# A change to a kernel

A Trainium2 kernel in Tile for eight cores. Each change is traced through the code before it is run; then its result is given, and at the end why.

## The inputs

From the reference program:

~~~python
kernel_name = 'mk_prb_d1_jaxref_r8_8d8976'
~~~

The reference program's inputs, by name, type and shape, before any split over the cores:

~~~text
L0_attn_x: bfloat16 [16, 256, 128]
L0_attn_Wq: bfloat16 [1024, 128]
L0_attn_Wk: bfloat16 [1024, 128]
L0_attn_Wv: bfloat16 [1024, 128]
L0_attn_Wa: bfloat16 [1024, 128]
L0_attn_ba: bfloat16 [1024]
L0_attn_Wb: bfloat16 [16, 128]
L0_attn_bb: bfloat16 [16]
L0_attn_Wg: bfloat16 [16, 128]
L0_attn_bg: bfloat16 [16]
L0_attn_WaR: bfloat16 [1024, 128]
L0_attn_baR: bfloat16 [1024]
L0_attn_Wo: bfloat16 [128, 1024]
L0_attn_ln_w: bfloat16 [128]
L0_attn_ln_b: bfloat16 [128]
L0_ffn_w1_w: bfloat16 [512, 128]
L0_ffn_w1_s: bfloat16 [512]
L0_ffn_w2_w: bfloat16 [512, 128]
L0_ffn_w2_s: bfloat16 [512]
L0_ffn_h1_w: bfloat16 [512, 512]
L0_ffn_h1_s: bfloat16 [512]
L0_ffn_h2_w: bfloat16 [512, 512]
L0_ffn_h2_s: bfloat16 [512]
L0_ffn_w3_w: bfloat16 [128, 512]
L0_ffn_w3_s: bfloat16 [128]
~~~

## The kernel

This version passes the check below.

~~~python
import numpy as np
import ml_dtypes
from contextlib import ExitStack
from concourse import mybir
ACT = mybir.ActivationFunctionType
ALU = mybir.AluOpType
BF = mybir.dt.bfloat16
F32 = mybir.dt.float32
LA_MAX = 220.0
def input_shard_spec():
    return {"L0_attn_x": (("core_a", "core_b", "hbm"), None, None)}
def _consts():
    i = np.arange(128)
    blk = i // 32
    same = (blk[:, None] == blk[None, :])
    tri = same * ((i[:, None] <= i[None, :]).astype(np.float32) - (i[:, None] % 32 <= 15).astype(np.float32))
    mid = ((blk[:, None] == np.arange(4)[None, :]) & (i[:, None] % 32 <= 15)).astype(np.float32)
    mid = np.concatenate([mid, np.zeros((128, 4), np.float32)], 1)
    s = (i % 32)[:, None]
    t = np.arange(32)[None, :]
    d = -(s < t).astype(np.float32)
    p = (s < t).astype(np.float32)
    q = (s <= t).astype(np.float32)
    i32 = (s == t).astype(np.float32)
    seln = np.zeros((128, 8, 32), np.float32)
    selb = np.zeros((128, 8, 128), np.float32)
    for hp in range(8):
        for par in range(2):
            seln[64 * par:64 * par + 64, hp, 2 * hp + par] = 1.0
            for ty in range(3):
                selb[32 * ty + 2 * hp + par, hp, 64 * par:64 * par + 64] = (-0.5, -1.0, -1.0)[ty]
    par = (blk[:, None] % 2 == np.arange(2)[None, :]).astype(np.float32)
    parts = [("par", par), ("ident", np.eye(128, dtype=np.float32)), ("trin", -tri), ("tria", tri), ("mid", mid),
             ("m96", np.concatenate([d, p, q], 1)), ("m64", np.concatenate([d, q], 1)), ("i32", i32),
             ("seln", seln.reshape(128, -1)), ("selb", selb.reshape(128, -1))]
    off, o = {}, 0
    for n, a in parts:
        off[n] = (o, o + a.shape[1])
        o += a.shape[1]
    return np.concatenate([a for _, a in parts], 1), off
def kernel(tc, ins, outs):
    nc = tc.nc
    V, S, G, T = nc.vector, nc.scalar, nc.gpsimd, nc.tensor
    I = {k[3:]: v for k, v in ins.items()}
    out = outs[0]
    with ExitStack() as es:
        c1 = es.enter_context(tc.sbuf_pool(name="c1", bufs=1))
        w2 = es.enter_context(tc.sbuf_pool(name="w2", bufs=2))
        wc = es.enter_context(tc.sbuf_pool(name="wc", bufs=2))
        pg = es.enter_context(tc.psum_pool(name="pg", bufs=8))
        def ps(dt=F32):
            return pg.tile([128, 512 if dt == F32 else 1024], dt, name="ps", tag="ps")
        def mm(o, l, r, start=True, stop=True):
            return T.matmul(o, l, r, start=start, stop=stop, skip_group_check=True)
        def act(o, i, f, **kw):
            return S.activation(o, i, f, **kw)
        def cp(eng, o, i):
            if eng is S:
                S.copy(o, i)
            else:
                V.tensor_copy(out=o, in_=i)
        def tt(o, a, b, op, eng=V):
            eng.tensor_tensor(out=o, in0=a, in1=b, op=op)
        S.preload_act_table_set("natural_log_exp_and_others")
        xt = c1.tile([128, 4, 128], BF, name="xt")
        for hf in range(2):
            nc.sync.dma_start(out=xt[:, 2 * hf:2 * hf + 2, :], in_=I["attn_x"][:, hf * 128:(hf + 1) * 128, :].rearrange("b t d -> t b d"))
        carr, off = _consts()
        ct = nc.inline_tensor(carr.astype(ml_dtypes.bfloat16), name="kconsts")
        cst = c1.tile([128, carr.shape[1]], BF, name="cst")
        nsm = off["trin"][0]
        nc.sync.dma_start(out=cst[:, :nsm], in_=ct[:, :nsm])
        wn = {}
        wnA = w2.tile([128, 4, 8, 128], BF, name="wnA", tag="Ai", bufs=1)
        wnB = w2.tile([128, 2, 8, 128], BF, name="wnB", tag="AA", bufs=1)
        for i, n in enumerate(("Wk", "Wa", "WaR", "Wq")):
            wn[n] = wnA[:, i]
        for i, n in enumerate(("Wv", "Wo")):
            wn[n] = wnB[:, i]
        def wload(n, eng):
            eng.dma_start(out=wn[n], in_=I["attn_" + n][:, :].rearrange("(r p) d -> p r d", p=128))
        wload("Wk", nc.sync)
        wload("Wa", nc.sync)
        nc.sync.dma_start(out=cst[:, nsm:], in_=ct[:, nsm:])
        barow = c1.tile([128, 1024], BF, name="barow")
        ones = c1.tile([128, 2, 128], BF, name="ones")
        bgb = c1.tile([128, 1], BF, name="bgb")
        bgn = c1.tile([32, 128], BF, name="bgn")
        V.memset(bgb[:], 0.0)
        V.memset(ones[:], 0.0)
        V.memset(ones[0:1, 0, :], 1.0)
        V.memset(ones[32:33, 1, :], 1.0)
        V.memset(barow[:], 0.0)
        lnwb = c1.tile([128, 2], BF, name="lnwb")
        G.dma_start(out=lnwb[:, 0:1], in_=I["attn_ln_w"][:].rearrange("(p o) -> p o", o=1))
        G.dma_start(out=lnwb[:, 1:2], in_=I["attn_ln_b"][:].rearrange("(p o) -> p o", o=1))
        G.dma_start(out=barow[0:1, :], in_=I["attn_ba"][:].rearrange("(o p) -> o p", o=1))
        G.dma_start(out=bgb[32:48, :], in_=I["attn_bb"][:].rearrange("(p o) -> p o", o=1))
        G.dma_start(out=bgb[64:80, :], in_=I["attn_bg"][:].rearrange("(p o) -> p o", o=1))
        G.dma_start(out=bgn[0:16, :], in_=I["attn_Wb"][:, :])
        G.dma_start(out=bgn[16:32, :], in_=I["attn_Wg"][:, :])
        G.dma_start(out=barow[32:33, :], in_=I["attn_baR"][:].rearrange("(o p) -> o p", o=1))
        wload("WaR", G)
        wload("Wq", G)
        wload("Wv", G)
        G.dma_start(out=wn["Wo"], in_=I["attn_Wo"][:, :].rearrange("p (r d) -> p r d", r=8))
        def C(n):
            return cst[:, off[n][0]:off[n][1]]
        ident, trin, tria = C("ident"), C("trin"), C("tria")
        midm = C("mid")[:, 0:4]
        m96, m64, i32 = C("m96"), C("m64"), C("i32")
        seln = C("seln").rearrange("p (h m) -> p h m", h=8)
        def bc(m, n):
            return m.unsqueeze(1).to_broadcast([128, n, m.shape[1]])
        epst = c1.tile([128, 1], F32, name="epst")
        V.memset(epst[:], 1e-5)
        st = c1.tile([128, 4, 6], F32, name="st")
        mv = c1.tile([128, 4, 2], F32, name="mv")
        for k in range(4):
            V.bn_stats(out=st[:, k, :], in_=xt[:, k, :])
            V.bn_aggr(out=mv[:, k, :], in_=st[:, k, :])
        rs = c1.tile([128, 4, 4], F32, name="rs")
        act(rs[:, :, 0], mv[:, :, 1], ACT.Ln, bias=epst[:])
        act(rs[:, :, 0], rs[:, :, 0], ACT.Exp, scale=-0.5)
        tt(rs[:, :, 1], rs[:, :, 0], rs[:, :, 0], ALU.mult)
        tt(rs[:, :, 1], rs[:, :, 1], mv[:, :, 1], ALU.mult)
        act(rs[:, :, 2], rs[:, :, 1], ACT.Ln, bias=epst[:])
        act(rs[:, :, 2], rs[:, :, 2], ACT.Exp, scale=-0.5)
        tt(rs[:, :, 3], rs[:, :, 2], rs[:, :, 0], ALU.mult)
        xn2 = c1.tile([128, 4, 128], BF, name="xn2")
        for k in range(4):
            V.tensor_scalar(out=xn2[:, k, :], in0=xt[:, k, :], scalar1=mv[:, k, 0:1], scalar2=rs[:, k, 3:4], op0=ALU.subtract, op1=ALU.mult)
        lnf = c1.tile([128, 2], F32, name="lnf")
        V.tensor_copy(out=lnf[:], in_=lnwb[:])
        xn2T = c1.tile([128, 512], BF, name="xn2T")
        p_ = ps(BF)
        for k in range(4):
            T.transpose(p_[:, k * 128:(k + 1) * 128], xn2[:, k, :], ident)
        V.tensor_scalar(out=xn2T[:], in0=p_[:, 0:512], scalar1=lnf[:, 0:1], scalar2=lnf[:, 1:2], op0=ALU.mult, op1=ALU.add)
        Fh = c1.tile([96, 4, 256], BF, name="Fh")
        G.memset(Fh[:], 0.0)
        nbg = c1.tile([128, 1], F32, name="nbg")
        lnbias = c1.tile([128, 1], F32, name="lnbias")
        V.memset(lnbias[0:32, :], 0.0)
        V.memset(lnbias[32:64, :], 1.0)
        V.memset(lnbias[64:128, :], 1.0)
        bgT = c1.tile([128, 2, 32], BF, name="bgT")
        V.memset(bgT[:], 0.0)
        def trans(dst, blocks, eng):
            p_ = ps(BF)
            for i, bl in enumerate(blocks):
                T.transpose(p_[:, i * 128:(i + 1) * 128], bl, ident)
            cp(eng, dst, p_[:, 0:128 * len(blocks)])
        WT = {}
        def wtrans(n, eng):
            WT[n] = c1.tile([128, 1024], BF, name="T" + n)
            trans(WT[n][:], [wn[n][:, r, :] for r in range(8)], eng)
        wtrans("Wk", S)
        wtrans("Wa", V)
        par = c1.tile([128, 2], F32, name="par")
        V.tensor_copy(out=par[:], in_=C("par"))
        wtrans("WaR", S)
        p_ = ps(BF)
        T.transpose(p_[:, 0:32], bgn[:], ident[0:32, 0:32])
        V.tensor_copy(out=bgT[:, :, 0:16], in_=p_[:, 0:32].rearrange("p (t h) -> p t h", t=2))
        G.tensor_scalar(out=nbg[:], in0=bgb[:], scalar1=-1.0, scalar2=None, op0=ALU.mult)
        Vt, Us, Ur, Ss, Sr, oT = {}, {}, {}, {}, {}, {}
        fsc = c1.tile([128, 2, 8, 2, 8], F32, name="fsc")
        H = [dict(), dict()]
        def alloc(hf):
            d = H[hf]
            d["KPQ"] = w2.tile([128, 8, 8, 96], BF, name="KPQ", tag="KPQ")
            d["KQR"] = w2.tile([128, 8, 8, 64], BF, name="KQR", tag="KQR")
            d["KnT"] = [w2.tile([128, 8, 4, 64], BF, name=f"KnT{s}", tag=f"KnT{s}") for s in range(2)]
            d["Gpq"] = w2.tile([128, 32, 96], BF, name="Gpq", tag="Gpq")
            d["Gqr"] = w2.tile([128, 32, 64], BF, name="Gqr", tag="Gqr")
            d["MT"] = [w2.tile([128, 32, 64], BF, name=f"MT{s}", tag=f"MT{s}") for s in range(2)]
        def phaseA(hf):
            d = H[hf]
            alloc(hf)
            n0 = hf * 256
            xs = xn2T[:, n0:n0 + 256]
            kb = w2.tile([128, 8, 256], BF, name="kb", tag="kb", bufs=1)
            qb = w2.tile([128, 8, 256], BF, name="qb", tag="qb", bufs=1)
            sp = w2.tile([128, 2, 2, 1024], BF, name="sp", tag="sp", bufs=1)
            def proj(dst, W, eng):
                for h2 in range(4):
                    p_ = ps()
                    for j in range(2):
                        mm(p_[:, j * 256:(j + 1) * 256], WT[W][:, (2 * h2 + j) * 128:(2 * h2 + j + 1) * 128], xs)
                    cp(eng, dst[:, 2 * h2:2 * h2 + 2, :], p_[:].rearrange("p (j n) -> p j n", j=2))
                    yield
            def alpha(si, W):
                for b in range(2):
                    ea = sp[:, si, b, :]
                    for j in range(2):
                        p_ = ps()
                        mm(p_[:], ones[:, si, :], barow[:, j * 512:(j + 1) * 512], start=True, stop=False)
                        mm(p_[:], xn2T[:, n0 + b * 128:n0 + (b + 1) * 128], WT[W][:, j * 512:(j + 1) * 512], start=False, stop=True)
                        act(sp[:, si, b, j * 512:(j + 1) * 512], p_[:], ACT.Exp, scale=-1.0)
                        yield
                    V.tensor_scalar(out=ea, in0=ea, scalar1=LA_MAX, scalar2=None, op0=ALU.min)
                    act(ea, ea, ACT.Ln, bias=1.0)
            yield from proj(kb, "Wk", V)
            yield from alpha(0, "Wa")
            k2 = w2.tile([128, 8, 256], BF, name="k2", tag="tmp", bufs=1)
            tt(k2[:], kb[:], kb[:], ALU.mult)
            p_ = ps()
            mm(p_[32:64, 0:256], bgT[:, 0, :], xs)
            mm(p_[64:96, 0:256], bgT[:, 1, :], xs)
            for hp in range(8):
                mm(p_[0:32, 0:256], seln[:, hp, :], k2[:, hp, :], start=hp == 0, stop=hp == 7)
            E = w2.tile([96, 256], F32, name="E", tag="E", bufs=1)
            act(E[32:64, :], p_[32:64, 0:256], ACT.Exp, scale=-1.0, bias=nbg[32:64, :])
            act(E[64:96, :], p_[64:96, 0:256], ACT.Exp, scale=-1.0, bias=nbg[64:96, :])
            V.tensor_scalar(out=E[0:32, :], in0=p_[0:32, 0:256], scalar1=1e-24, scalar2=None, op0=ALU.max)
            V.tensor_scalar(out=E[:], in0=E[:], scalar1=1e30, scalar2=None, op0=ALU.min)
            F = w2.tile([96, 256], F32, name="F", tag="F", bufs=1)
            act(F[:], E[:], ACT.Ln, bias=lnbias[0:96, :])
            for ty in range(3):
                r3 = slice(32 * ty, 32 * ty + 32)
                V.tensor_copy(out=Fh[r3, ty, :], in_=F[r3, :])
            tt(Fh[0:32, 3, :], F[0:32, :], Fh[0:32, 0, :], ALU.subtract)
            yield
            if hf == 0:
                wtrans("Wq", V)
                wtrans("Wv", V)
                wtrans("Wo", S)
                yield
            yield from alpha(1, "WaR")
            rnb = w2.tile([128, 8, 256], BF, name="rnb", tag="tmp", bufs=1)
            def sb(hp):
                return C("selb")[0:96, hp * 128:(hp + 1) * 128]
            for h2 in range(4):
                p_ = ps()
                for j in range(2):
                    mm(p_[:, j * 256:(j + 1) * 256], sb(2 * h2 + j), Fh[:, 0, :], start=True, stop=False)
                    mm(p_[:, j * 256:(j + 1) * 256], sb(2 * h2 + j), Fh[:, 3, :], start=False, stop=True)
                act(rnb[:, 2 * h2:2 * h2 + 2, :], p_[:].rearrange("p (j n) -> p j n", j=2), ACT.Exp)
                yield
            kh = kb
            tt(kh[:], kb[:], rnb[:], ALU.mult)
            yield from proj(qb, "Wq", S)
            AA = w2.tile([128, 2, 8, 8, 34], BF, name="AA", tag="AA", bufs=1)
            Ai = w2.tile([128, 2, 2, 8, 128], BF, name="Ai", tag="Ai", bufs=1)
            d["Kn"] = Kn = [Ai[:, s] for s in range(2)]
            KPQ, KQR = d["KPQ"], d["KQR"]
            pm = ps()
            pmv = pm[:, 0:128].rearrange("p (s h j) -> p s h j", s=2, h=8)
            for si in range(2):
                for hp in range(8):
                    for b in range(2):
                        mm(pmv[:, si, hp, b * 4:(b + 1) * 4], sp[:, si, b, hp * 128:(hp + 1) * 128], midm)
            RN = w2.tile([128, 2, 8, 2, 4], F32, name="RN", tag="RN")
            d["RN"] = RN
            act(AA[:, :, :, :, 1], pmv, ACT.Exp)
            act(RN[:].rearrange("p s h b c -> p s h (b c)"), pmv, ACT.Exp, scale=-1.0)
            yield
            kx = [None, None]
            for g in range(2):
                hs = slice(4 * g, 4 * g + 4)
                for hp in range(4 * g, 4 * g + 4):
                    pd = ps()
                    pdv = pd[:].rearrange("p (s n) -> p s n", s=2)
                    for si in range(2):
                        for b in range(2):
                            mm(pdv[:, si, b * 128:(b + 1) * 128], sp[:, si, b, hp * 128:(hp + 1) * 128], trin)
                    act(AA[:, :, hp, :, 2:34], pdv.rearrange("p s (j t) -> p s j t", j=8), ACT.Exp)
                    yield
                    pn = ps()
                    pnv = pn[:].rearrange("p (s n) -> p s n", s=2)
                    for si in range(2):
                        mm(pnv[:, si, :], sb(hp), Fh[:, 1 + si, :], start=si == 0, stop=False)
                    for si in range(2):
                        for b in range(2):
                            mm(pnv[:, si, b * 128:(b + 1) * 128], sp[:, si, b, hp * 128:(hp + 1) * 128], tria, start=False, stop=True)
                    act(Ai[:, :, :, hp, :], pnv.rearrange("p s (b n) -> p s b n", b=2), ACT.Exp)
                    yield
                khv = kh[:, hs, :].rearrange("p h (j t) -> p h j t", j=8)
                qv = qb[:, hs, :].rearrange("p h (j t) -> p h j t", j=8)
                def av(si, o):
                    return AA[:, si, hs, :, o:o + 32]
                tt(KPQ[:, hs, :, 0:32], khv, av(0, 2), ALU.mult)
                for si in range(2):
                    for b in range(2):
                        tt(Kn[si][:, b, hs], kh[:, hs, b * 128:(b + 1) * 128], Kn[si][:, b, hs], ALU.mult)
                    if si == 0:
                        tt(KQR[:, hs, :, 0:32], khv, av(1, 2), ALU.mult)
                tt(KPQ[:, hs, :, 32:64], khv, av(0, 1), ALU.mult, G)
                tt(KPQ[:, hs, :, 64:96], qv, av(0, 2), ALU.mult, V if g or hf == 0 else G)
                tt(KQR[:, hs, :, 32:64], qv, av(1, 2), ALU.mult, V if g == 0 or hf == 0 else G)
                d["ready", g] = True
                yield
            fv = fsc[:, :, :, :, 4 * hf:4 * hf + 4]
            for si in range(2):
                A33 = AA[:, si].rearrange("p h (b c) x -> p h b c x", b=2)
                tt(fv[:, si, :, :, 0:3], A33[:, :, :, 0:3, 33], RN[:, si, :, :, 1:4], ALU.mult)
                if hf == 0:
                    V.tensor_copy(out=fsc[:, si, :, :, 3], in_=A33[:, :, :, 3, 33])
            Vn = w2.tile([128, 2, 2, 512], BF, name="Vn", tag="sp", bufs=1)
            wv = WT["Wv"][:].rearrange("k (h p i) -> k h p i", h=8, p=2)
            for b in range(2):
                for p in range(2):
                    p_ = ps()
                    mm(p_[:].rearrange("p (h i) -> p h i", h=8), xn2T[:, n0 + b * 128:n0 + b * 128 + 128], wv[:, :, p, :])
                    cp(V if p else S, Vn[:, b, p, :], p_[:])
                yield
            for cc in range(4):
                v_ = Vt[4 * hf + cc] = wc.tile([128, 512], BF, name="Vt", tag="Vt", bufs=5)
                for p in range(2):
                    for b in range(2):
                        y = 2 * b + p
                        nc.sync.dma_start(out=v_[32 * y:32 * y + 32, :], in_=Vn[32 * cc:32 * cc + 32, b, p, :])
            for si in range(2):
                kx = w2.tile([128, 2, 8, 128], BF, name="kx", tag="tmp", bufs=1)
                kt = d["KnT"][si]
                for b in range(2):
                    trans(kx[:, b].rearrange("p h n -> p (h n)"), [Kn[si][:, b, hp, :] for hp in range(8)], S)
                    for cc in range(4):
                        for p in range(2):
                            y = 2 * b + p
                            nc.sync.dma_start(out=kt[32 * y:32 * y + 32, :, cc, :], in_=kx[32 * cc:32 * cc + 32, b, :, 64 * p:64 * p + 64])
                    yield
        YP = [(2 * b + p, p, b) for p in range(2) for b in range(2)]
        def inv(hf, si, g):
            d = H[hf]
            us = range(16 * g, 16 * g + 16)
            gs = slice(16 * g, 16 * g + 16)
            kn = d["Kn"][si]
            rhs = (d["KPQ"], d["KQR"])[si]
            tg = f"{si}{g}"
            gt, n, mask = ((d["Gpq"], 96, m96), (d["Gqr"], 64, m64))[si]
            G_ = gt[:, gs, :]
            per = 4 if si == 0 else 8
            PB = wc.tile([128, 16, 64], BF, name="PB", tag="PB" + tg, bufs=1)
            PM = wc.tile([128, 16, 64], BF, name="PM", tag="PM" + tg, bufs=1)
            for u0 in range(0, 16, per):
                p_ = ps()
                pv = p_[:, 0:per * n].rearrange("p (u n) -> p u n", n=n)
                for u in range(u0, u0 + per):
                    hp, cc = 4 * g + u // 4, u % 4
                    for y, p, b in YP:
                        mm(pv[32 * y:32 * y + 32, u - u0, :], kn[64 * p:64 * p + 64, b, hp, cc * 32:cc * 32 + 32],
                           rhs[64 * p:64 * p + 64, hp, b * 4 + cc, 0:n])
                tt(G_[:, u0:u0 + per, :], pv, bc(mask, per), ALU.mult)
                yield
            def pair(dst, src):
                V.tensor_scalar(out=dst[:, :, 0:32], in0=src, scalar1=par[:, 0:1], scalar2=None, op0=ALU.mult)
                act(dst[:, :, 32:64], src, ACT.Copy, scale=par[:, 1:2])
            def ptile():
                return wc.tile([128, 16, 32], BF, name="P", tag="P", bufs=2)
            def transp(src):
                P = ptile()
                V.transpose(out=P[:], in_=src)
                for i in range(2):
                    V.tensor_scalar(out=PB[:, :, 32 * i:32 * i + 32], in0=P[:], scalar1=par[:, i:i + 1], scalar2=None, op0=ALU.mult)
            PT0 = G_[:, :, 0:32]
            fl = "p u n -> p (u n)"
            transp(PT0)
            tt(PM[:, :, 32:64], PT0, bc(i32, 16), ALU.add)
            yield
            def addm(o, m):
                for b in range(2):
                    q = slice(64 * b, 64 * b + 64)
                    mm(o[q], ident[q, 64 * b:64 * b + 64], m[q], start=False)
            def sq(rhs_, n, u0=0, nu=16):
                pv = ps()[:, 0:nu * n].rearrange("p (u n) -> p u n", n=n)
                for u in range(u0, u0 + nu):
                    for b in range(2):
                        q = slice(64 * b, 64 * b + 64)
                        mm(pv[q, u - u0, :], PB[q, u, :], rhs_[q, u, :], start=u == u0, stop=False)
                return pv
            pv = sq(PT0, 32)
            cp(S, PM[:, :, 0:32], pv)
            transp(PM[:, :, 0:32])
            yield
            for k in range(3):
                for u0 in (0, 8):
                    us_ = slice(u0, u0 + 8)
                    pv = sq(PM, 64, u0, 8)
                    addm(pv[:, :, 32:64], PM[:, us_, 32:64])
                    cp(S, PM[:, us_, :], pv)
                transp(PM[:, :, 0:32])
                yield
            pv = sq(PM[:, :, 32:64], 32)
            addm(pv, PM[:, :, 32:64])
            pair(d["MT"][si][:, gs, :], pv)
            yield
        rr = {}
        def link(c, si):
            hf, cc = c // 4, c % 4
            d = H[hf]
            K = (d["KPQ"], d["KQR"])[si]
            Sh = (Ss, Sr)[si]
            Uh = (Us, Ur)[si]
            if c == 4:
                for b in range(2):
                    sv = Sh[4][b][:].rearrange("p (h i) -> p h i", h=8)
                    tt(sv, sv, d["RN"][:, si, :, b, 0].unsqueeze(2).to_broadcast([128, 8, 64]), ALU.mult)
            src = Vt[c][:] if si == 0 else rr[c][:]
            if c > 0:
                px = ps()
                for hp in range(8):
                    for y, p, b in YP:
                        mm(px[32 * y:32 * y + 32, hp * 64:(hp + 1) * 64], K[64 * p:64 * p + 64, hp, b * 4 + cc, 0:32],
                           Sh[c][b][64 * p:64 * p + 64, hp * 64:(hp + 1) * 64])
                rhs = wc.tile([128, 512], BF, name="rhs", tag=f"rhs{si}", bufs=1)
                tt(rhs[:], src, px[:], ALU.subtract)
                rh = rhs[:]
                yield
            else:
                rh = src
            pu = ps()
            U = Uh[c] = wc.tile([128, 512], BF, name=f"U{si}", tag=f"U{si}", bufs=2)
            for hp in range(8):
                for b in range(2):
                    q = slice(64 * b, 64 * b + 64)
                    mm(pu[q, hp * 64:(hp + 1) * 64], d["MT"][si][q, hp * 4 + cc, :], rh[q, hp * 64:(hp + 1) * 64])
            S.copy(U[:], pu[:])
            yield
            if c < 7:
                Sh[c + 1] = [wc.tile([128, 512], BF, name=f"S{si}{b}", tag=f"S{si}{b}", bufs=3 - si) for b in range(2)]
                for b in range(2):
                    pst = ps()
                    if c > 0:
                        mm(pst[:], ident, Sh[c][b][:], start=True, stop=False)
                    for hp in range(8):
                        for p in range(2):
                            q = slice(32 * (2 * b + p), 32 * (2 * b + p) + 32)
                            mm(pst[64 * p:64 * p + 64, hp * 64:(hp + 1) * 64],
                               d["KnT"][si][q, hp, cc, :], U[q, hp * 64:(hp + 1) * 64], start=(c == 0), stop=True)
                    tt(Sh[c + 1][b][:].rearrange("p (h i) -> p h i", h=8), pst[:].rearrange("p (h i) -> p h i", h=8),
                       fsc[:, si, :, b, c].unsqueeze(2).to_broadcast([128, 8, 64]), ALU.mult)
                yield
            if si == 0:
                pp = ps()
                if c > 0:
                    for hp in range(8):
                        for y, p, b in YP:
                            mm(pp[32 * y:32 * y + 32, hp * 64:(hp + 1) * 64], K[64 * p:64 * p + 64, hp, b * 4 + cc, 32:64],
                               Sh[c][b][64 * p:64 * p + 64, hp * 64:(hp + 1) * 64], start=hp == 0, stop=False)
                for hp in range(8):
                    for y, p, b in YP:
                        q = slice(32 * y, 32 * y + 32)
                        mm(pp[q, hp * 64:(hp + 1) * 64], d["Gpq"][q, hp * 4 + cc, 32:64], U[q, hp * 64:(hp + 1) * 64],
                           start=(c == 0), stop=True)
                r_ = rr[c] = wc.tile([128, 512], BF, name="rr", tag="rr", bufs=2)
                tt(r_[:], Vt[c][:], pp[:], ALU.subtract)
                V.tensor_scalar(out=r_[:], in0=r_[:], scalar1=1.0, scalar2=-1.0, op0=ALU.min, op1=ALU.max)
                yield
        def ochunk(c):
            hf, cc = c // 4, c % 4
            d = H[hf]
            for b in range(2):
                if cc == 0:
                    oT[hf, b] = wc.tile([128, 8, 128], BF, name="oT", tag=f"oT{b}", bufs=1)
                po = ps()
                pv = po[:, 0:256].rearrange("p (h n) -> p h n", h=8)
                if c > 0:
                    for hp in range(8):
                        for p in range(2):
                            q = slice(64 * p, 64 * p + 64)
                            mm(pv[q, hp, :], Ss[c][b][q, hp * 64:(hp + 1) * 64], d["KPQ"][q, hp, b * 4 + cc, 64:96], start=hp == 0, stop=False)
                            mm(pv[q, hp, :], Sr[c][b][q, hp * 64:(hp + 1) * 64], d["KQR"][q, hp, b * 4 + cc, 32:64], start=False, stop=False)
                for hp in range(8):
                    for p in range(2):
                        q = slice(64 * p, 64 * p + 64)
                        y = slice(32 * (2 * b + p), 32 * (2 * b + p) + 32)
                        mm(pv[q, hp, :], Us[c][y, hp * 64:(hp + 1) * 64], d["Gpq"][y, hp * 4 + cc, 64:96], start=(c == 0 and hp == 0), stop=False)
                        mm(pv[q, hp, :], Ur[c][y, hp * 64:(hp + 1) * 64], d["Gqr"][y, hp * 4 + cc, 32:64], start=False, stop=True)
                S.copy(oT[hf, b][:, :, cc * 32:(cc + 1) * 32], pv)
                yield
            if cc == 3:
                outproj(hf)
                yield
        res = c1.tile([128, 4, 128], F32, name="res")
        def ffn():
            fA = w2.tile([128, 2, 4, 512], BF, name="fA", tag="AA", bufs=1)
            fB = w2.tile([128, 3584], BF, name="fB", tag="sp", bufs=1)
            fn = {"h1": fA[:, 0], "h2": fA[:, 1], "w1": fB[:, 0:512].rearrange("p (r d) -> p r d", r=4),
                  "w2": fB[:, 512:1024].rearrange("p (r d) -> p r d", r=4)}
            nw3, w3s = fB[:, 2048:2560], fB[:, 2560:3072]
            fsb = c1.tile([128, 17], BF, name="fsb")
            for i, n in enumerate(("w1", "w2", "h1", "h2")):
                nc.sync.dma_start(out=fsb[:, 4 * i:4 * i + 4], in_=I["ffn_%s_s" % n][:].rearrange("(o p) -> p o", p=128))
            nc.sync.dma_start(out=fsb[:, 16:17], in_=I["ffn_w3_s"][:].rearrange("(p o) -> p o", o=1))
            for n in ("w1", "w2", "h1", "h2"):
                nc.sync.dma_start(out=fn[n], in_=I["ffn_%s_w" % n][:, :].rearrange("(r p) d -> p r d", p=128))
            nc.sync.dma_start(out=nw3, in_=I["ffn_w3_w"][:, :])
            ft = w2.tile([128, 4, 512], BF, name="ft", tag="KnT0")
            xn = ft[:, 0].rearrange("p (k d) -> p k d", k=4)
            xnf = w2.tile([128, 4, 128], F32, name="xnf", tag="tmp", bufs=1)
            for k in range(4):
                G.tensor_scalar(out=xnf[:, k, :], in0=xt[:, k, :], scalar1=mv[:, k, 0:1], scalar2=rs[:, k, 0:1], op0=ALU.subtract, op1=ALU.mult)
            G.tensor_copy(out=xn, in_=xnf[:])
            tt(res[:], xnf[:], xt[:], ALU.add, G)
            yield
            fs = c1.tile([128, 17], F32, name="fs")
            V.tensor_copy(out=fs[:], in_=fsb[:])
            xnT = ft[:, 1]
            trans(xnT, [xn[:, k, :] for k in range(4)], V)
            yield
            w1T = ft[:, 2]
            w2T = ft[:, 3]
            trans(w1T, [fn["w1"][:, r, :] for r in range(4)], V)
            yield
            trans(w2T, [fn["w2"][:, r, :] for r in range(4)], S)
            yield
            hT = {}
            hTt = w2.tile([128, 2, 4, 512], BF, name="hTt", tag="Ai", bufs=1)
            for i, n in enumerate(("h1", "h2")):
                hT[n] = hTt[:, i]
                for ib in range(0, 4, 2):
                    p_ = ps(BF)
                    for j in range(2):
                        for ob in range(4):
                            T.transpose(p_[:, j * 512 + ob * 128:j * 512 + (ob + 1) * 128], fn[n][:, ob, (ib + j) * 128:(ib + j + 1) * 128], ident)
                    cp(V if ib else S, hT[n][:, ib:ib + 2, :], p_[:].rearrange("p (j n) -> p j n", j=2))
                    yield
            V.tensor_scalar(out=w3s, in0=nw3, scalar1=fs[:, 16:17], scalar2=None, op0=ALU.mult)
            w3T = fB[:, 3072:3584].rearrange("p (a b) -> p a b", a=4)
            trans(fB[:, 3072:3584], [w3s[:, i * 128:(i + 1) * 128] for i in range(4)], V)
            yield
            s1 = w2.tile([128, 4, 512], BF, name="s1", tag="kb", bufs=1)
            for ob in range(4):
                pa = ps()
                mm(pa[:], w1T[:, ob * 128:(ob + 1) * 128], xnT)
                act(s1[:, ob, :], pa[:], ACT.Silu, scale=fs[:, ob:ob + 1])
                pb = ps()
                mm(pb[:], w2T[:, ob * 128:(ob + 1) * 128], xnT)
                V.scalar_tensor_tensor(out=s1[:, ob, :], in0=pb[:], scalar=fs[:, 4 + ob:5 + ob], in1=s1[:, ob, :], op0=ALU.mult, op1=ALU.mult)
                yield
            cur = s1
            for li, n in enumerate(("h1", "h2")):
                nx = w2.tile([128, 4, 512], BF, name="g" + n, tag=("qb", "tmp")[li], bufs=1)
                for ob in range(4):
                    pa = ps()
                    for ib in range(4):
                        mm(pa[:], hT[n][:, ib, ob * 128:(ob + 1) * 128], cur[:, ib, :], start=ib == 0, stop=ib == 3)
                    act(nx[:, ob, :], pa[:], ACT.Gelu, scale=fs[:, 8 + 4 * li + ob:9 + 4 * li + ob])
                    yield
                cur = nx
            pf = ps()
            for k in range(4):
                for ib in range(4):
                    mm(pf[:, k * 128:(k + 1) * 128], cur[:, ib, k * 128:(k + 1) * 128], w3T[:, ib, :], start=ib == 0, stop=ib == 3)
            tt(res[:], res[:], pf[:].rearrange("p (k d) -> p k d", k=4), ALU.add)
            yield
        att = {}
        def outproj(hf):
            WoT = WT["Wo"][:].rearrange("p (h d) -> p h d", h=8)
            pf = ps()
            for b in range(2):
                for hp in range(8):
                    mm(pf[:, b * 128:(b + 1) * 128], oT[hf, b][:, hp, :], WoT[:, hp, :], start=hp == 0, stop=hp == 7)
            if hf == 0:
                att[hf] = c1.tile([128, 256], F32, name="att")[:]
                S.copy(att[hf], pf[:, 0:256])
            else:
                att[hf] = pf[:, 0:256]
        def outphase(hf):
            mine = c1.tile([128, 2, 128], BF, name=f"mine{hf}")
            tt(mine[:], att[hf].rearrange("p (b d) -> p b d", b=2), res[:, 2 * hf:2 * hf + 2, :], ALU.add)
            every = w2.tile([128, 8, 256], BF, name=f"every{hf}", tag=("kb", "qb")[hf], bufs=1)
            with tc.collective(replica_groups=[list(range(8))], shared_outs=[every[:]], sems=1) as cc:
                (recv,) = cc.sems
                cc.remote_dma_broadcast_einops(every[:], mine[:].rearrange("p b d -> p (b d)"), remote_sem=recv, repeat="R p f -> S p R f")
                cc.wait_inc(recv, 16, acquire=[every[:]])
            nc.sync.dma_start(out=out[:, hf * 128:(hf + 1) * 128, :].rearrange("r t d -> t r d"),
                              in_=every[:].rearrange("p r (b d) -> p (r b) d", b=2))
        def rrobin(*gens):
            gens = list(gens)
            while gens:
                for g_ in list(gens):
                    try:
                        next(g_)
                    except StopIteration:
                        gens.remove(g_)
        def until(gen, cond):
            for _ in gen:
                if cond():
                    return
        def lockstep(*gens):
            gens = list(gens)
            while gens:
                for g_ in list(gens):
                    try:
                        next(g_)
                    except StopIteration:
                        gens.remove(g_)
                yield
        def links(lo, hi, rtail):
            for c in range(lo, hi):
                gl = [link(c, 0)]
                if c > 0:
                    gl.append(link(c - 1, 1))
                yield from lockstep(*gl)
                if c > 0:
                    yield from ochunk(c - 1)
            if rtail:
                yield from link(hi - 1, 1)
                yield from ochunk(hi - 1)
        def mix(*pairs):
            live = [[g_, w_, 0.0] for g_, w_ in pairs]
            while live:
                for e in list(live):
                    e[2] += e[1]
                    while e[2] >= 1:
                        e[2] -= 1
                        try:
                            next(e[0])
                        except StopIteration:
                            live.remove(e)
                            break
                yield
        def run(gen):
            for _ in gen:
                pass
        def seq(*gens):
            for g_ in gens:
                yield from g_
        a0 = phaseA(0)
        until(a0, lambda: H[0].get(("ready", 0)))
        i00, i10 = inv(0, 0, 0), inv(0, 1, 0)
        until(mix((a0, 1), (i00, 0.4), (i10, 0.4)), lambda: H[0].get(("ready", 1)))
        a1 = phaseA(1)
        inv0 = lockstep(i00, i10, inv(0, 0, 1), inv(0, 1, 1))
        until(mix((inv0, 1), (a0, 1)), lambda: a0.gi_frame is None)
        alive = lambda g_: g_.gi_frame is not None
        m = mix((inv0, 1), (a1, 2))
        until(m, lambda: not alive(inv0))
        def a1gen():
            for _ in a1:
                yield
                if H[1].get(("ready", 1)):
                    break
            yield from lockstep(a1, inv(1, 0, 0), inv(1, 1, 0), inv(1, 0, 1), inv(1, 1, 1))
        run(mix((links(0, 4, False), 1), (a1gen(), 1)))
        run(mix((links(4, 8, True), 1), (ffn(), 1)))
        outphase(0)
        outphase(1)
~~~

## The check

Each version is built for the chip and then run in the instruction-level simulator with its race detector on. The run must end, and the outputs must be finite and agree with the reference within bounds. A version can fail by a data race, a semaphore race, a deadlock, NaN or inf, wrong values, a read of memory that it has not written, or a refusal by the build. The simulator fills memory that was never written with NaN and refuses most reads of bytes that still belong to an earlier tile. Tile gives a tile its slot at its first write; tiles of one tag take their slots in the order in which the code first writes them, while other ready work may be reordered; a deadlock over slots is found when the kernel is built. The race detector takes semaphore waits and drains, with what follows from them, as order. Queue order serves between TensorE's matmuls and transposes, except in the row-tile case below; on another engine it does not order a compute instruction's write after an earlier compute instruction's read, whatever the distance. It also counts as data races, when nothing orders them, two engines on one PSUM bank and 32-partition quadrant, reads included; two matmuls from different row tiles of one tiling mode into one bank and quadrant; and two Pool instructions in which different Q7 cores both read or both write the same 16 partitions, the cores being counted from each operand's start partition. A wait on an engine's compute instruction covers its earlier compute instructions. Most reads of SBUF or PSUM bytes last written under another tensor's name are refused, padding included.

## Change 1, to the kernel above

~~~diff
--- before.py
+++ after.py
@@ -28,7 +28,7 @@
         for par in range(2):
             seln[64 * par:64 * par + 64, hp, 2 * hp + par] = 1.0
             for ty in range(3):
-                selb[32 * ty + 2 * hp + par, hp, 64 * par:64 * par + 64] = (-0.5, -1.0, -1.0)[ty]
+                selb[32 * ty + 2 * hp + par, hp, 64 * par:64 * par + 64] = -0.5
     par = (blk[:, None] % 2 == np.arange(2)[None, :]).astype(np.float32)
     parts = [("par", par), ("ident", np.eye(128, dtype=np.float32)), ("trin", -tri), ("tria", tri), ("mid", mid),
              ("m96", np.concatenate([d, p, q], 1)), ("m64", np.concatenate([d, q], 1)), ("i32", i32),
@@ -75,8 +75,8 @@
         wnB = w2.tile([128, 2, 8, 128], BF, name="wnB", tag="AA", bufs=1)
         for i, n in enumerate(("Wk", "Wa", "WaR", "Wq")):
             wn[n] = wnA[:, i]
-        for i, n in enumerate(("Wv", "Wo")):
-            wn[n] = wnB[:, i]
+        wn["Wv"] = wnB[:, 0]
+        wn["Wo"] = w2.tile([128, 8, 128], BF, name="wnO", tag="KnT1")[:]
         def wload(n, eng):
             eng.dma_start(out=wn[n], in_=I["attn_" + n][:, :].rearrange("(r p) d -> p r d", p=128))
         wload("Wk", nc.sync)
@@ -137,7 +137,7 @@
         for k in range(4):
             T.transpose(p_[:, k * 128:(k + 1) * 128], xn2[:, k, :], ident)
         V.tensor_scalar(out=xn2T[:], in0=p_[:, 0:512], scalar1=lnf[:, 0:1], scalar2=lnf[:, 1:2], op0=ALU.mult, op1=ALU.add)
-        Fh = c1.tile([96, 4, 256], BF, name="Fh")
+        Fh = c1.tile([96, 3, 256], BF, name="Fh")
         G.memset(Fh[:], 0.0)
         nbg = c1.tile([128, 1], F32, name="nbg")
         lnbias = c1.tile([128, 1], F32, name="lnbias")
@@ -178,6 +178,9 @@
         def phaseA(hf):
             d = H[hf]
             alloc(hf)
+            if hf == 1:
+                wtrans("Wo", S)
+                yield
             n0 = hf * 256
             xs = xn2T[:, n0:n0 + 256]
             kb = w2.tile([128, 8, 256], BF, name="kb", tag="kb", bufs=1)
@@ -203,29 +206,29 @@
                     act(ea, ea, ACT.Ln, bias=1.0)
             yield from proj(kb, "Wk", V)
             yield from alpha(0, "Wa")
-            k2 = w2.tile([128, 8, 256], BF, name="k2", tag="tmp", bufs=1)
-            tt(k2[:], kb[:], kb[:], ALU.mult)
-            p_ = ps()
-            mm(p_[32:64, 0:256], bgT[:, 0, :], xs)
-            mm(p_[64:96, 0:256], bgT[:, 1, :], xs)
-            for hp in range(8):
-                mm(p_[0:32, 0:256], seln[:, hp, :], k2[:, hp, :], start=hp == 0, stop=hp == 7)
-            E = w2.tile([96, 256], F32, name="E", tag="E", bufs=1)
-            act(E[32:64, :], p_[32:64, 0:256], ACT.Exp, scale=-1.0, bias=nbg[32:64, :])
-            act(E[64:96, :], p_[64:96, 0:256], ACT.Exp, scale=-1.0, bias=nbg[64:96, :])
-            V.tensor_scalar(out=E[0:32, :], in0=p_[0:32, 0:256], scalar1=1e-24, scalar2=None, op0=ALU.max)
-            V.tensor_scalar(out=E[:], in0=E[:], scalar1=1e30, scalar2=None, op0=ALU.min)
-            F = w2.tile([96, 256], F32, name="F", tag="F", bufs=1)
-            act(F[:], E[:], ACT.Ln, bias=lnbias[0:96, :])
-            for ty in range(3):
-                r3 = slice(32 * ty, 32 * ty + 32)
-                V.tensor_copy(out=Fh[r3, ty, :], in_=F[r3, :])
-            tt(Fh[0:32, 3, :], F[0:32, :], Fh[0:32, 0, :], ALU.subtract)
+            with tc.high_priority():
+                k2 = w2.tile([128, 8, 256], BF, name="k2", tag="tmp", bufs=1)
+                tt(k2[:], kb[:], kb[:], ALU.mult)
+                p_ = ps()
+                mm(p_[32:64, 0:256], bgT[:, 0, :], xs)
+                mm(p_[64:96, 0:256], bgT[:, 1, :], xs)
+                for hp in range(8):
+                    mm(p_[0:32, 0:256], seln[:, hp, :], k2[:, hp, :], start=hp == 0, stop=hp == 7)
+                E = w2.tile([96, 256], F32, name="E", tag="E", bufs=1)
+                act(E[32:64, :], p_[32:64, 0:256], ACT.Exp, scale=-1.0, bias=nbg[32:64, :])
+                act(E[64:96, :], p_[64:96, 0:256], ACT.Exp, scale=-1.0, bias=nbg[64:96, :])
+                V.tensor_scalar(out=E[0:32, :], in0=p_[0:32, 0:256], scalar1=1e-24, scalar2=None, op0=ALU.max)
+                V.tensor_scalar(out=E[:], in0=E[:], scalar1=1e30, scalar2=None, op0=ALU.min)
+                F = w2.tile([96, 256], F32, name="F", tag="F", bufs=1)
+                act(F[:], E[:], ACT.Ln, bias=lnbias[0:96, :])
+                for ty in range(3):
+                    r3 = slice(32 * ty, 32 * ty + 32)
+                    V.tensor_scalar(out=Fh[r3, ty, :], in0=F[r3, :], scalar1=1.0 + (ty > 0), scalar2=None, op0=ALU.mult)
+                tt(Fh[32:64, 0, :], F[0:32, :], Fh[0:32, 0, :], ALU.subtract)
             yield
             if hf == 0:
                 wtrans("Wq", V)
                 wtrans("Wv", V)
-                wtrans("Wo", S)
                 yield
             yield from alpha(1, "WaR")
             rnb = w2.tile([128, 8, 256], BF, name="rnb", tag="tmp", bufs=1)
@@ -234,8 +237,7 @@
             for h2 in range(4):
                 p_ = ps()
                 for j in range(2):
-                    mm(p_[:, j * 256:(j + 1) * 256], sb(2 * h2 + j), Fh[:, 0, :], start=True, stop=False)
-                    mm(p_[:, j * 256:(j + 1) * 256], sb(2 * h2 + j), Fh[:, 3, :], start=False, stop=True)
+                    mm(p_[:, j * 256:(j + 1) * 256], sb(2 * h2 + j), Fh[:, 0, :])
                 act(rnb[:, 2 * h2:2 * h2 + 2, :], p_[:].rearrange("p (j n) -> p j n", j=2), ACT.Exp)
                 yield
             kh = kb
~~~

### Trace

1. The hunks in order.
 - `_consts`: every live entry of `selb` becomes -0.5 (bf16 constant, shape unchanged).
 - Weights: `wnB[:, 1]` goes unused. `Wo` lands in a new tile `wnO`, [128, 8, 128] bf16, pool `w2`, tag `KnT1`.
 - `Fh` goes from [96, 4, 256] to [96, 3, 256].
 - `phaseA(1)` starts with `wtrans("Wo", S)` and one yield.
 - The norm block moves under `tc.high_priority()`. The copies into `Fh` become multiplies by 1 or 2, and the residual goes to `Fh[32:64, 0, :]`.
 - `wtrans("Wo", S)` leaves `phaseA(0)`.
 - The `rnb` loop uses one matmul per j in place of two.

2. Arithmetic of `selb` and `Fh`. `Fh[r3, ty, :]` is scaled by `1.0 + (ty > 0)`, so the factors are 1.0, 2.0, 2.0.
 - Slot 1 holds 2F in rows 32:64. Against -0.5 this gives -F, as the old -1.0 did. Doubling in bf16 is exact, so rounding is unchanged.
 - Slot 2, rows 64:96, works the same way.
 - Slot 0 holds the bf16 part in rows 0:32 and the residual in rows 32:64. Column group hp selects rows 2hp+par and 32+2hp+par, both at -0.5, so the sum is -0.5(hi + residual). That is what the two old matmuls accumulated.

3. Do rows that should be zero stay zero? The full 96 rows contract. In slot 0, rows 64:96 keep the zero of `G.memset(Fh[:], 0.0)`. In slot 1, rows 0:32 and 64:96 are never written after the memset. In slot 2, rows 0:64 are likewise untouched. The residual write touches slot 0 only and cannot leak into the `pn` matmuls, which use `Fh[:, 1 + si, :]`, indices 1 and 2 of 3. No index 3 remains, since the `stop=True` matmul on `Fh[:, 3, :]` was removed.

4. Finite values: rows 16:32 of the norm block are unselected sums, zero, clamped to 1e-24, with log about -55. Their residual is small and finite, and meets `selb` zeros. No 0 × inf arises.

5. Is `tt(Fh[32:64, 0, :], F[0:32, :], Fh[0:32, 0, :], ...)` legal? Both inputs start in quadrant 0 and the output in quadrant 1, 32 partitions each. The Trainium skill's page on the Vector engine asks that two SBUF inputs start in the same quadrant, and they do. Its model tracks the output's start quadrant separately. The fp32 and bf16 input mix is the old one. Input and output do not overlap: rows 0:32 against rows 32:64.

6. Order on `Fh`. The multiply for ty=0 writes rows 0:32 of slot 0, and the subtract reads it on the same engine. Tile records that read-after-write and supplies the wait. In half 1 the writes follow the half-0 reads by the `rnb` and `pn` matmuls; Tile records those write-after-read edges, and a priority does not remove an edge.

7. PSUM in the `rnb` loop. For each h2, j=0 writes columns 0:256 and j=1 columns 256:512 of one bank, each with the default `start=True`. The second start clears the bank's bits but not its data, by the Trainium skill's PSUM page. Nothing accumulates afterwards, so columns 0:256 keep their values. The `pn` group, with `start=si == 0`, is unchanged.

8. Slots of tag `KnT1`, two buffers. A `KnT1` tile is 8·4·64·2 = 4096 bytes per partition; `wnO` is 8·128·2 = 2048 and fits. First writes in code order are these.
 - `wnO`, by the Pool-queue DMA, takes slot 0.
 - Half 0's `KnT[1]`, by the DMAs at the end of `phaseA(0)`, takes slot 1.
 - Half 1's `KnT[1]` takes slot 0 again.
 The third needs `wnO` released, and its only readers are the eight transposes at the start of `phaseA(1)`. Those need the DMA, a PSUM tile and ScalarE, none of which waits on half 1's `KnT[1]`. No cycle forms.

9. Does `alloc(1)` before the Wo transpose claim slot 0 early? It only calls `tile()`; the slot is taken at the first write, near the end of `phaseA(1)`. The call order does not matter.

10. Is `WT["Wo"]` written before use? `outproj(0)` is called from `ochunk(3)`, which `links(4, 8, True)` reaches at c=4. `a1` is first stepped in `m = mix((inv0, 1), (a1, 2))`, whose first pass advances it even if `inv0` were exhausted. The transposes are therefore traced earlier. `wn["Wo"][:, r, :]` is 128 by 128 for r=0..7, filled by the DMA view `"p (r d) -> p r d"` under the name `wnO`.

11. `wnB` now holds `Wv` only. Its second half is neither written nor read. The tile is released after the `Wv` transposes in `phaseA(0)`, before `AA` is first written, so tag `AA` still rotates.

12. The extra yield delays `a1` by one step. Its `Ai`, `AA` and `sp` writes come later relative to `inv0`, whose reads of `Kn` of half 0 are in its first steps. `a1gen` still stops on `("ready", 1)`. `Vt` with five buffers keeps its order.

13. Can the priority block deadlock? It contains no yield. `k2` takes the single `tmp` slot after half 0's second `kx`, in code order. `kx` needs PSUM tiles that precede `p_` in tag order, and DMAs into half 0's `KnT[1]`, which has slot 1. So `kx` can finish whether or not `p_` already holds a bank. `E` and `F` have one buffer each and are read within the block, apart from nothing later. The Trainium skill does not say how a priority is applied; dependencies and tag order still hold.

14. Space: `Fh` falls by 512 bytes and no tag grows.

15. Weighing. No fault was found. The riskiest new access is half 1's `KnT[1]` reusing the bytes of `wnO`; it is closed by `wtrans("Wo", S)` at the start of `phaseA(1)`. The cross-quadrant residual is closed by inputs sharing a quadrant and by `selb` rows 32:64 being -0.5. The forecast is a pass, with slight doubt about scheduling under the priority.

Verdict before the run: it passes the check (chance of passing: 85 in 100).

### Result

The version passed the check.

## Why change 1 passed

A near version deadlocked:

~~~text
concourse.bass_interp.DeadlockException: Deadlock detected!
Tile AA_370 (needed by I-406, InstActivation from kernel.py::56) is waiting for a slot of tag 'AA' (without tag= or offset=, a tile's tag is its name) of pool 'w2' (bufs=1); all of that tag's slots are held by wnB_113.
If the tiles on a line above must be live at the same time, raise bufs= for their tag or give some of them another tag.
Core 0, ins I-407, InstActivation from kernel.py::56 deadlocked waiting for instruction I-406, InstActivation from kernel.py::56 to start in instruction I-407
[cut]
~~~

From that version to this one:

~~~diff
--- before.py
+++ after.py
@@ -76,6 +76,6 @@
         for i, n in enumerate(("Wk", "Wa", "WaR", "Wq")):
             wn[n] = wnA[:, i]
-        for i, n in enumerate(("Wv", "Wo")):
-            wn[n] = wnB[:, i]
+        wn["Wv"] = wnB[:, 0]
+        wn["Wo"] = w2.tile([128, 8, 128], BF, name="wnO", tag="KnT1")[:]
         def wload(n, eng):
             eng.dma_start(out=wn[n], in_=I["attn_" + n][:, :].rearrange("(r p) d -> p r d", p=128))
~~~

The risky move is taking `wtrans("Wo", S)` out of `phaseA(0)` and putting it at the start of `phaseA(1)`. Tag `AA` has `bufs=1`, and `wnB` is its first tile. The first write of `AA` is the `act(AA[:, :, :, :, 1], pmv, ACT.Exp)` of `phaseA(0)`, which is written before any of `phaseA(1)`. Had `Wo` stayed in `wnB[:, 1]`, its transposes would be a reader of `wnB` that comes after that write, and here their PSUM tile must, by tag order, follow PSUM tiles of `inv` whose first writes need `AA`, so the only slot could not be freed in time.

The near version shows this: `AA_370`, needed by I-406, an activation, waits for tag `AA`, whose slots "are held by wnB_113". The printed diff from it changes only where `Wo` lives.

Here `wnB` holds `Wv` alone. Its last reader is `wtrans("Wv", V)` in `phaseA(0)`, ahead of `AA`. `Wo` sits in `wnO`, tag `KnT1` of `w2`, with two buffers: `wnO`, then half 0's `KnT[1]`, then half 1's `KnT[1]`. Only the third needs `wnO` gone, and its first write comes at the end of `phaseA(1)`, long after the transposes.

The rule, a tile's slot is free only after its last accessor, comes from the message and from Tile's release per tile. In the kernel before the change, `wtrans("Wo", S)` stood in `phaseA(0)` ahead of `AA`, so `wnB` could be released in time.

On a chip. No chip run of this version is shown, and a pass in the simulator leaves that open.

The trace in hindsight. The forecast was right. Steps 8 and 11 decided it: `wnO` is released before half 1's `KnT[1]`, and `wnB` after the `Wv` transposes, before `AA`. Step 11 closed the place where the near version broke, though step 15 ranked the `KnT1` reuse above it.

Step 12 says the reads of half 0's `Kn` are in `inv0`'s "first steps", and the code bears this out. `inv0` is a lockstep of the begun `i00` and `i10` with `inv(0, 0, 1)` and `inv(0, 1, 1)`; in each generator the `kn` reads fill the opening trips, four for si=0 and two for si=1, so the begun ones have at most their remainder left and every read falls within the first four trips of `inv0`.

The pass settles the doubt about `high_priority` in the simulator only.

To carry over. When a tile's reader is moved later in the code, check every tile that shares its storage tag: with `bufs=1`, a next tile's first write that now comes before the moved reader can deadlock, unless the reader is ready work that Tile can reorder ahead of it; then raise `bufs=` for the tag, give the moved data another tag, or keep the first write after the moved reader.
